# A change to a kernel

A Trainium2 kernel in raw Bass. Each change is traced through the code before it is run; then its result is given, and at the end why.

## The inputs

From the reference program:

~~~python
kernel_name = 'mk_seq_postln_d1_jaxref_r4_ce4fcf'
_drawn_inputs = setup_inputs
def setup_inputs(seed: int=0):
    np.random.seed(seed)
    _w = jnp.asarray
    def _L0_attn_setup():
        import jax, jax.numpy as jnp
        import numpy as np
        B, N, D = (2, 512, 256)
        H, FD, HD = (16, 16, 64)
        ENC = 128
        EPS = 1e-12
        RD = 4.0
        RRD = 2.0
        R2 = float(np.sqrt(2.0))
        def taylor_exp(x):
            x2 = (x[..., :, None] * x[..., None, :]).reshape(*x.shape[:-1], FD * FD) / R2
            return jnp.concatenate([jnp.ones_like(x[..., :1]), x / RRD, x2 / RD], axis=-1)
        key = jax.random.key(seed)
        ks = jax.random.split(key, 7)
        s = 1.0 / np.sqrt(D)
        x = jax.random.normal(ks[0], (B, N, D), dtype=jnp.float32)
        Wq = jax.random.normal(ks[1], (H * FD, D), dtype=jnp.float32) * s
        Wk = jax.random.normal(ks[2], (H * FD, D), dtype=jnp.float32) * s
        Wv = jax.random.normal(ks[3], (H * HD, D), dtype=jnp.float32) * s
        Wk_enc = jax.random.normal(ks[4], (H * FD, D), dtype=jnp.float32) * s
        Wv_enc = jax.random.normal(ks[5], (H * HD, D), dtype=jnp.float32) * s
        Wout = jax.random.normal(ks[6], (D, H * HD), dtype=jnp.float32) * s
        return {'x': x, 'Wq': Wq, 'Wk': Wk, 'Wv': Wv, 'Wk_enc': Wk_enc, 'Wv_enc': Wv_enc, 'Wout': Wout}
    _L0_attn_in = _L0_attn_setup()
    def _L0_ffn_setup():
        import jax, jax.numpy as jnp
        import numpy as np
        E, H, I = (8, 256, 1024)
        B, S = (4, 512)
        key = jax.random.key(seed)
        k0, k1, k2, k3 = jax.random.split(key, 4)
        s = 0.02
        return {'hidden_states': jax.random.normal(k0, (B, S, H), dtype=jnp.float32), 'w1': jax.random.normal(k1, (E, H, I), dtype=jnp.float32) * s, 'b1': jnp.zeros((E, I), dtype=jnp.float32), 'w2': jax.random.normal(k2, (E, I, H), dtype=jnp.float32) * s, 'b2': jnp.zeros((E, H), dtype=jnp.float32), 'wr': jax.random.normal(k3, (H, E), dtype=jnp.float32) * s, 'br': jnp.zeros((E,), dtype=jnp.float32)}
    _L0_ffn_in = _L0_ffn_setup()
    _d = {'L0_attn_x': _L0_attn_in['x'], 'L0_attn_Wq': _L0_attn_in['Wq'], 'L0_attn_Wk': _L0_attn_in['Wk'], 'L0_attn_Wv': _L0_attn_in['Wv'], 'L0_attn_Wk_enc': _L0_attn_in['Wk_enc'], 'L0_attn_Wv_enc': _L0_attn_in['Wv_enc'], 'L0_attn_Wout': _L0_attn_in['Wout'], 'L0_ffn_w1': _L0_ffn_in['w1'], 'L0_ffn_b1': _L0_ffn_in['b1'], 'L0_ffn_w2': _L0_ffn_in['w2'], 'L0_ffn_b2': _L0_ffn_in['b2'], 'L0_ffn_wr': _L0_ffn_in['wr'], 'L0_ffn_br': _L0_ffn_in['br']}
    _x0 = _d['L0_attn_x']
    _d['L0_attn_x'] = jax.random.normal(jax.random.fold_in(jax.random.key(seed), 1), (8, 512, 256), dtype=_x0.dtype)
    del _x0
    return _d
def setup_inputs(seed=0):
    import zlib
    import numpy as np
    out = dict(_drawn_inputs(seed))
    spreads = {'L0_ffn_b1': (0.0, 0.409), 'L0_ffn_b2': (0.0, 0.1), 'L0_ffn_br': (0.0, 0.1)}
    factors = {}
    for name, (base, spread) in spreads.items():
        noise = np.random.default_rng([zlib.crc32(name.encode()), seed]).standard_normal(out[name].shape)
        drawn = base * np.exp(spread * noise) if base else spread * noise
        out[name] = jnp.asarray(drawn.astype(out[name].dtype))
    for name, factor in factors.items():
        out[name] = (out[name] * factor).astype(out[name].dtype)
    return out
~~~

## The kernel

This version passes the check below. Parts that the changes do not touch are left out, as marked.

~~~python
from contextlib import ExitStack
import numpy as np
import concourse.bass as bass
from concourse import mybir
F32 = mybir.dt.float32
F32R = mybir.dt.float32r
BF16 = mybir.dt.bfloat16
I32 = mybir.dt.int32
ALU = mybir.AluOpType
ACT = mybir.ActivationFunctionType
AX = mybir.AxisListType
P = 128
B, N, D = 8, 512, 256
H, FD, HD = 16, 16, 64
NT = N // P
KD = D // P
PAIRS = H // 2
PM = 4
NK = N + P
E, I = 8, 1024
TOK = B * N
TT = TOK // P
IC = I // P
SLOTS = TT + E - 1
CQ = float(1.0 / (4.0 * np.sqrt(2.0)))
HALF_ROOT = float(np.sqrt(0.5))
EPS_Z, EPS_LN = 1e-12, 1e-5
SKIP = 2 * TOK
UNITS, GAPS, WIDTH = 4, 32, 1792
UNIT_BLOCKS = [[(NT, 0, 0)], [(0, 0, 0)], [(3, 384, 0), (1, 128, 128)], [(2, 256, 0)]]
UNIT_AT, UNIT_COLS = [0, 512, 1024, 1536], [512, 512, 512, 256]
FIXED, FIXES = [0, 2, 4, 6], 6
RING, ATT, INV = 4, 13, 4
V_LATE_AT = {0: 0, 1: 1, 2: 2, 3: 3, 5: 4}
QK_AT = {10: 0, 12: 1, 14: 2, 25: 3, 27: 4}
OUT_AT = {15: 0, 17: 1, 19: 2, 21: 3}
V_EARLY_AT = {16: 0, 18: 1, 20: 2, 22: 3, 24: 4}
TURN_AT, ROUTER_AT = {26: 0, 28: 1}, 30
XH_GAP, XL_GAP = 6, 7
NORM_AT = {4: 0, 5: 1, 6: 2, 8: 3, 9: 4, 10: 5, 12: 6, 13: 7}
INVERT_GAP, MOMENTS_GAP, CENTRE_GAP, RSTD_GAP = 1, 22, 24, 23
COPY_UNIT, DEN_UNIT = 0, 3
QH = N // 2
PIECES, PW = 8, 512
HI_AT = {10: 0, 13: 1, 16: 2, 19: 3, 22: 4, 25: 5, 27: 6, 29: 7}
LO_AT = {11: 0, 14: 1, 17: 2, 20: 3, 23: 4, 26: 5, 28: 6, 30: 7}
KEPT = 5
# ... lines 48 to 65 left out
PIECE_NO = piece_numbers()
def attention_and_experts(nc, xT_in, x_in, wqk_in, wv_in, wo_in, w1_in, b1_in, w2_in, b2_in, wr_in, br_in, out):
    ybuf = nc.dram_tensor("attention_rows", [TOK + 1, D], F32).ap()
    inv_rows = nc.dram_tensor("inv_rows", [H, N], F32).ap()
    k_rows = nc.dram_tensor("k_rows", [2, H, 4, FD, NK], F32).ap()
    q_rows = nc.dram_tensor("q_rows", [2, H, 4, FD, N], F32).ap()
    w_parts = nc.dram_tensor("w_parts", [E, P, 2, PIECES, PW], F32).ap()
    with ExitStack() as ctx:
        def sem(name):
            return ctx.enter_context(nc.semaphore(name))
        logits = ctx.enter_context(nc.sbuf_tensor("logits", [P, TT, E], F32))
        ident = ctx.enter_context(nc.sbuf_tensor("ident", [P, P], F32))
        tables = (
            ctx.enter_context(nc.sbuf_tensor("falling", [P, E], F32)),
            ctx.enter_context(nc.sbuf_tensor("tile_starts", [P, TT], F32)),
            ctx.enter_context(nc.sbuf_tensor("count128", [P, P], F32)),
            ctx.enter_context(nc.sbuf_tensor("before", [P, P], BF16)),
            ctx.enter_context(nc.sbuf_tensor("ones", [P, P], BF16)),
            ctx.enter_context(nc.sbuf_tensor("ones32", [P, TT], F32)),
# ... lines 85 to 88 left out
def attention(nc, sem, xT_in, x_in, wqk_in, wv_in, wo_in, wr_in, br_in, ybuf, inv_rows, k_rows, q_rows,
              w1_in, w2_in, w_parts, logits, ident, tables):
    falling, tile_starts, count128, before, ones, ones32 = tables
    with ExitStack() as ctx:
        def sb(name, shape, dt=F32):
            return ctx.enter_context(nc.sbuf_tensor(name, shape, dt))
        def ps(name, shape):
            return ctx.enter_context(nc.psum_tensor(name, shape, F32))
# ... lines 97 to 154 left out
        STEPS = 2 * NT
# ... lines 156 to 158 left out
        def staged(n):
            return att[:, 8 + n, :] if n < 3 else att[:, 2 * (n - 3):2 * (n - 3) + 2, :]
        def out_bank(t):
            return slot[t // 2][:, t % 2, 0:D]
        def nth(b, kind, i):
            return PIECE_NO[b, kind, i]
# ... lines 165 to 167 left out
            def load_x(b):
                if b > 0:
                    sp.wait_ge(x_split, 2 * b)
                if b > 1:
                    for r in range(2):
                        sp.wait_ge(low_out[r], 16 * (b - 1) * PIECES // 2)
                sp.dma_start(xT[:, :, :], xT_in[b]).then_inc(xT_loaded, 16)
            def load_rows(b):
                if b > 0:
                    sp.wait_ge(y_stored, 16 * b)
                    sp.wait_ge(piece_full, nth(b - 1, "turn", 1) + 1)
                sp.dma_start(y[:, :, :], x_in[b]).then_inc(y_loaded, 16)
# ... lines 180 to 184 left out
                def low_made(i):
                    if b == 0:
                        sp.wait_ge(first_low, i + 1)
                    else:
                        sp.wait_ge(piece_read, nth(b, "qk", i) + 1)
# ... lines 190 to 223 left out
            def load_inverse(b, g):
                n = b * PAIRS // 2 + g
                if n >= INV // 2:
                    sp.wait_ge(normalised, 2 * (n - INV // 2 + 1))
                at = 2 * n % INV
                sp.wait_ge(inv_out, 64 * (b + 1))
                for s in range(2):
                    rows = inv_rows[PAIRS * s + 2 * g:PAIRS * s + 2 * g + 2, :]
                    sp.dma_start(inv[HD * s:HD * s + HD, at:at + 2, :],
                                 rows.partition_broadcast(HD)).then_inc(inv_loaded[n % (INV // 2)], 16)
            def store_rows(b):
                sp.wait_ge(y_ready, NT * (b + 1))
                sp.dma_start(ybuf[1:TOK + 1, :].rearrange("(b t p) d -> b p t d", p=P, t=NT)[b],
                             y[:, :, :]).then_inc(y_stored, 16)
# ... lines 238 to 248 left out
            def store_part(b, j):
                n = b * PIECES + j
                sp.wait_ge(part_high, n + 1)
                sp.dma_start(w_parts[b, :, 0, j, :], part_h[:, :].bitcast(F32)).then_inc(high_out, 16)
                sp.wait_ge(part_low, n + 1)
                sp.dma_start(w_parts[b, :, 1, j, :], xT[:, j % 2, :]).then_inc(low_out[j % 2], 16)
# ... lines 255 to 360 left out
            def deviation(b):
                pool.wait_ge(y_step, STEPS * (b + 1))
                pool.tensor_tensor(rstd[:, :], mv[:, :, 1], eps[:, :].to_broadcast([P, NT]),
                                   ALU.add).then_inc(rstd_step, 1)
                pool.wait_ge(rstd_step, 2 * b + 1)
                pool.tensor_tensor(rstd[:, :], rstd[:, :], minus_half[:, :].to_broadcast([P, NT]),
                                   ALU.pow).then_inc(rstd_step, 1)
# ... lines 368 to 379 left out
            def square(n, u):
                at, cols = UNIT_AT[u], UNIT_COLS[u]
                act.wait_ge(scored, UNITS * n + u + 1)
                if n >= 2:
                    act.wait_ge(den_full, n - 1)
                act.activation(w[:, n % 2, :, at:at + cols], slot[u % 2][:, :, 0:cols], ACT.Square,
                               bias=HALF_ROOT).then_inc(squared, 1)
            def add_half(n):
                act.wait_ge(squared, UNITS * n + 1)
                act.activation(w[:, n % 2, :, 0:N], w[:, n % 2, :, 0:N], ACT.Identity, bias=0.5).then_inc(enc_ready, 1)
            def copy_first(t):
                act.wait_ge(first_full, 5 + t + 1)
                act.activation(values[:, t, 0:512], first_bank[5 + t], ACT.Copy).then_inc(first_copied, 1)
            def copy_values(b, c, t):
                act.wait_ge(piece_full, nth(b, "v", 5 * c + t) + 1)
                act.activation(values[:, t, 512 * c:512 * c + 512], piece[:, :], ACT.Copy).then_inc(piece_read, 1)
# ... lines 396 to 406 left out
            def part_high_of(b, j):
                n = b * PIECES + j
                act.wait_ge(part_in[j % 2], 16 * (n // 2 + 1))
                if n > 0:
                    act.wait_ge(high_out, 16 * n)
                    act.wait_ge(part_low, n)
                act.activation(part_h[:, :], xT[:, j % 2, :], ACT.Copy).then_inc(part_high, 1)
            def split_x_high(b):
                act.wait_ge(xT_loaded, 16 * (b + 1))
                act.wait_ge(piece_full, nth(b - 1, "v", 9) + 1)
                act.activation(xh[:, :, :], xT[:, :, :], ACT.Copy).then_inc(x_split, 1)
            def copy_turned(b, k):
                act.wait_ge(piece_full, nth(b, "turn", k) + 1)
                bank = osum[1] if b == B - 1 and k == 1 else piece
                act.activation(yT[:, 4 * k:4 * k + 4, :], bank[:, :].rearrange("p (t n) -> p t n", n=P),
                               ACT.Copy).then_inc(piece_read, 1)
            def copy_att(n):
                act.wait_ge(weighed, UNITS * (n + 1))
                if n == 0:
                    act.wait_ge(w_split, 22)
                if n >= ATT:
                    act.wait_ge(piece_full, nth((n - ATT) // PAIRS, "out", NT - 1) + 1)
                act.activation(att[:, n % ATT, :], osum[n % 2][:, :], ACT.Copy).then_inc(att_copied, 1)
            def copy_den(b):
                act.wait_ge(den_full, PAIRS * (b + 1))
                if b > 0:
                    act.wait_ge(inv_out, 64 * b)
                else:
                    act.wait_ge(small_loaded, 64)
                act.activation(den_sb[:, :], den[:, 0:QH], ACT.Identity, bias=EPS_Z).then_inc(den_copied, 1)
# ... lines 437 to 473 left out
            def split_qk(n):
                hi, lo = (t[:, n, :, :].rearrange("p k n -> p (k n)") for t in (wqk_h, wqk_l))
                dve.wait_ge(w_loaded[n], 16)
                dve.tensor_copy(hi, staged(n)).then_inc(w_split, 1)
                dve.wait_ge(w_split, 2 * n + 1)
                dve.tensor_tensor(lo, staged(n), hi.bitcast(F32), ALU.subtract).then_inc(w_split, 1)
            def split_v(c, n):
                hi, lo = (t[:, n // 2, n % 2, 512 * c:512 * c + 512] for t in (wv_h, wv_l))
                src = staged(3 + n)[:, c, :]
                dve.wait_ge(w_loaded[3 + n], 16)
                dve.tensor_copy(hi, src).then_inc(w_split, 1)
                dve.wait_ge(w_split, 6 + 2 * (4 * c + n) + 1)
                dve.tensor_tensor(lo, src, hi.bitcast(F32), ALU.subtract).then_inc(w_split, 1)
            def split_x_low(b):
                dve.wait_ge(xT_loaded, 16 * (b + 1))
                dve.wait_ge(x_split, 2 * b + 1)
                dve.tensor_tensor(xl[:, :, :], xT[:, :, :], xh[:, :, :].bitcast(F32), ALU.subtract).then_inc(x_split, 1)
            def part_low_of(b, j):
                dve.wait_ge(part_high, b * PIECES + j + 1)
                dve.tensor_tensor(xT[:, j % 2, :].bitcast(F32R), xT[:, j % 2, :], part_h[:, :].bitcast(F32),
                                  ALU.subtract).then_inc(part_low, 1)
            def low_qk(b, i):
                dve.wait_ge(qk_hi, 5 * b + i + 1)
                hi = (qh[:, 0, :], kh[:, 0, 0:N], kh[:, :, N:NK], qh[:, 1, :], kh[:, 1, 0:N])[i]
                dst = (ql[:, 0, :], kl[:, 0, 0:N], kl[:, :, N:NK], ql[:, 1, :], kl[:, 1, 0:N])[i]
                bank = first_bank[i] if b == 0 else piece[:, :]
                src = bank[:, 0:2 * P].rearrange("p (m n) -> p m n", m=2) if i == 2 else bank
                dve.scalar_tensor_tensor(dst, src, CQ if i in (0, 3) else 1.0, hi.bitcast(F32), ALU.mult,
                                         ALU.subtract).then_inc(first_low if b == 0 else piece_read, 1)
            def finish_weights(n, u):
                src = w[:, n % 2, :, UNIT_AT[u]:UNIT_AT[u] + UNIT_COLS[u]]
                cut = (0, P, 2 * P, P)[u]
                dve.wait_ge(squared, UNITS * n + u + 1)
                if cut:
                    dve.scalar_tensor_tensor(src[:, :, 0:cut], src[:, :, 0:cut], 0.5,
                                             mask[:, 0:cut].unsqueeze(1).to_broadcast([P, 2, cut]), ALU.add,
                                             ALU.mult).then_inc(w_ready, 1)
                dve.tensor_scalar(src[:, :, cut:], src[:, :, cut:], 0.5, None, ALU.add).then_inc(w_ready, 1)
            def invert(b):
                dve.wait_ge(den_copied, b + 1)
                dve.reciprocal(den_sb[:, :], den_sb[:, :]).then_inc(inverted, 1)
            def normalise(n):
                dve.wait_ge(inv_loaded[n // 2 % (INV // 2)], 32 * (n // INV + 1))
                dve.wait_ge(att_copied, n + 1)
                dve.tensor_tensor(att[:, n % ATT, :], att[:, n % ATT, :], inv[:, n % INV, :],
                                  ALU.mult).then_inc(normalised, 1)
            def pick(p):
                if p == 0:
                    dve.wait_ge(inverted, B)
                    dve.wait_ge(paired, 1)
                dve.tensor_scalar(inv[:, p // 2, QH * (p % 2):QH * (p % 2) + QH], den_sb[:, :], of_pair[:, p:p + 1],
                                  None, ALU.mult).then_inc(picked, 1)
            def normalise_last(p):
                n = (B - 1) * PAIRS + p
                dve.wait_ge(spread, p + 1)
                dve.wait_ge(att_copied, n + 1)
                dve.tensor_tensor(att[:, n % ATT, :], att[:, n % ATT, :], spread_bank[p % 2][:, :],
                                  ALU.mult).then_inc(normalised, 1)
            def residual_last(t):
                dve.wait_ge(out_full, t + 1)
                if t == 0:
                    dve.wait_ge(y_loaded, 16 * B)
                dve.tensor_tensor(y[:, t, :], out_bank(t), y[:, t, :], ALU.add).then_inc(out_read, 1)
                dve.wait_ge(out_read, t + 1)
                dve.bn_stats(stats[:, t, :], y[:, t, :]).then_inc(y_step, 1)
            def residual(b, t):
                dve.wait_ge(piece_full, nth(b, "out", t) + 1)
                dve.wait_ge(y_loaded, 16 * (b + 1))
                dve.tensor_tensor(y[:, t, :], piece[:, 0:D], y[:, t, :], ALU.add).then_inc(piece_read, 1)
                dve.wait_ge(piece_read, nth(b, "out", t) + 1)
                dve.bn_stats(stats[:, t, :], y[:, t, :]).then_inc(y_step, 1)
            def moments(b):
                dve.wait_ge(y_step, STEPS * b + NT)
                for t in range(NT):
                    dve.bn_aggr(mv[:, t, :], stats[:, t, :]).then_inc(y_step, 1)
            def centre(b):
                dve.wait_ge(rstd_step, 2 * b + 2)
                for t in range(NT):
                    dve.tensor_scalar(y[:, t, :], y[:, t, :], mv[:, t, 0:1], rstd[:, t:t + 1], ALU.subtract,
                                      ALU.mult).then_inc(y_ready, 1)
            def logits_of(b):
                dve.wait_ge(piece_full, nth(b, "router", 0) + 1)
                dve.tensor_tensor(logits[:, bass.ts(b, NT), :], piece[:, 0:NT * E].rearrange("p (t e) -> p t e", e=E),
                                  br[:, :].unsqueeze(1).to_broadcast([P, NT, E]), ALU.add).then_inc(piece_read, 1)
# ... lines 558 to 614 left out
            def three(dst, wh, wl, vh, vl):
                parts = [(wh, vh), (wh, vl), (wl, vh)]
                for n, (a, k) in enumerate((a, k) for a in range(3) for k in range(KD)):
                    last = pe.matmul(dst, parts[a][0](k), parts[a][1](k), start=(n == 0), stop=(n == 3 * KD - 1),
                                     skip_group_check=True)
                return last
            def take_piece(b, kind, i):
                if nth(b, kind, i) > 0:
                    pe.wait_ge(piece_read, nth(b, kind, i))
            def project_qk(b, i):
                which, ms, cols = ((0, (0,), N), (1, (0,), N), (2, (0, 1), P), (0, (1,), N), (1, (1,), N))[i]
                if b > 0:
                    take_piece(b, "qk", i)
                if i == 0:
                    pe.wait_ge(x_split, 2 * (b + 1))
                if b == 0:
                    pe.wait_ge(w_split, 2 * (which + 1))
                bank = first_bank[i] if b == 0 else piece[:, :]
                for n, m in enumerate(ms):
                    last = three(bank[:, n * cols:(n + 1) * cols],
                                 lambda k: wqk_h[:, which, k, m * P:m * P + P],
                                 lambda k: wqk_l[:, which, k, m * P:m * P + P],
                                 lambda k: xh[:, k, 0:cols], lambda k: xl[:, k, 0:cols])
                last.then_inc(first_full if b == 0 else piece_full, 1)
            def project_values(b, c, t):
                enc = int(t == NT)
                a, cols = 0 if enc else t * P, slice(512 * c, 512 * c + 512)
                first = b == 0 and c == 0
                if not first:
                    take_piece(b, "v", 5 * c + t)
                elif t == 3:
                    pe.wait_ge(first_low, 5)
                elif t == 4:
                    pe.wait_ge(first_copied, 1)
                if b == 0:
                    pe.wait_ge(w_split, (10, 14, 18, 22)[2 * c + enc])
                last = three(first_bank[5 + t] if first else piece[:, :], lambda k: xh[:, k, a:a + P], lambda k: xl[:, k, a:a + P],
                             lambda k: wv_h[:, enc, k, cols], lambda k: wv_l[:, enc, k, cols])
                last.then_inc(first_full if first else piece_full, 1)
            def output(b, t):
                take_piece(b, "out", t)
                if t == 0:
                    pe.wait_ge(normalised, PAIRS * (b + 1))
                    if b == 0:
                        pe.wait_ge(small_loaded, 64)
                for p in range(PAIRS):
                    last = pe.matmul(piece[:, 0:D], att[:, (b * PAIRS + p) % ATT, t * P:t * P + P], wo[:, p, :],
                                     start=(p == 0), stop=(p == PAIRS - 1))
                last.then_inc(piece_full, 1)
            def spread_inverse(p):
                pe.wait_ge(picked, p + 1)
                if p == 0:
                    pe.wait_ge(att_copied, (B - 1) * PAIRS + PAIRS - 1)
                if p >= 2:
                    pe.wait_ge(normalised, (B - 1) * PAIRS + p - 1)
                for c in range(2):
                    cols = spread_bank[p % 2][:, :].rearrange("p (t c n) -> p t c n", c=2, n=64)[:, :, c, :]
                    last = pe.matmul(cols, of_group[:, c, :],
                                     inv[:, p // 2, QH * (p % 2):QH * (p % 2) + QH], start=True, stop=True)
                last.then_inc(spread, 1)
            def output_last(p):
                n = (B - 1) * PAIRS + p
                pe.wait_ge(normalised, n + 1)
                if p == 0:
                    pe.wait_ge(squared, UNITS * PAIRS * B)
                for t in range(NT):
                    last = pe.matmul(out_bank(t), att[:, n % ATT, t * P:t * P + P], wo[:, p, :], start=(p == 0),
                                     stop=(p == PAIRS - 1), skip_group_check=True)
                    if p == PAIRS - 1:
                        last.then_inc(out_full, 1)
            def turn_rows(b, k):
                bank = osum[1] if b == B - 1 and k == 1 else piece
                if bank is piece:
                    take_piece(b, "turn", k)
                else:
                    pe.wait_ge(att_copied, B * PAIRS)
                if k == 0:
                    pe.wait_ge(y_ready, NT * (b + 1))
                for n in range(4):
                    t, c = 2 * k + n // KD, n % KD
                    last = pe.transpose(bank[:, n * P:n * P + P], y[:, t, c * P:c * P + P], ident[:, :])
                last.then_inc(piece_full, 1)
            def router(b):
                take_piece(b, "router", 0)
                for t in range(NT):
                    for k in range(KD):
                        last = pe.matmul(piece[:, t * E:(t + 1) * E], yT[:, t * KD + k, :], wr[:, k, :],
                                         start=(k == 0), stop=(k == KD - 1), skip_group_check=True)
                last.then_inc(piece_full, 1)
            def scores(n, u):
                if u == 0:
                    pe.wait_ge(op_ready[n // 2 % 2], 32 * (n // RING + 1))
                if n == 0 and u < 2:
                    pe.wait_ge(first_low, 2 * u + 2)
                if UNITS * n + u >= 2:
                    pe.wait_ge(squared, UNITS * n + u - 1)
                for j, q0, col in UNIT_BLOCKS[u]:
                    for s in range(2):
                        last = pe.matmul(slot[u % 2][:, s, col:col + N - q0],
                                         kop[HD * s:HD * s + HD, n % RING, j * P:j * P + P],
                                         qop[HD * s:HD * s + HD, n % RING, q0:N], start=True, stop=True,
                                         skip_group_check=True)
                last.then_inc(scored, 1)
            def weigh(n, u):
                p = n % PAIRS
                if u == 0:
                    pe.wait_ge(enc_ready, n + 1)
                else:
                    pe.wait_ge(w_ready, FIXES * n + FIXED[u])
                if u == 0 and n >= 2:
                    pe.wait_ge(att_copied, n - 1)
                if u == 0 and n == 0:
                    pe.wait_ge(first_copied, 5)
                elif u == 0 and p % 4 == 0:
                    pe.wait_ge(piece_read, nth(n // PAIRS, "v", 9 if p else 4) + 1)
                for j, q0, col in UNIT_BLOCKS[u]:
                    for s in range(2):
                        h, at = 2 * p + s, UNIT_AT[u] + col
                        last = pe.matmul(osum[n % 2][HD * s:HD * s + HD, q0:N], values[:, j, h * HD:h * HD + HD],
                                         w[:, n % 2, s, at:at + N - q0], start=(u == 0), stop=(u == UNITS - 1),
                                         skip_group_check=True)
                last.then_inc(weighed, 1)
            def denominators(n):
                b, p = n // PAIRS, n % PAIRS
                pe.wait_ge(wsummed, 2 * n + 2)
                if p == 0 and b > 0:
                    pe.wait_ge(den_copied, b)
                summands = [(0, lambda s: wsum[:, n % 2, s, :]), (2, lambda s: w[:, n % 2, s, 3 * N:WIDTH]),
                            (3, lambda s: w[:, n % 2, s, 2 * N:2 * N + P])]
                for k, (t0, src) in enumerate(summands):
                    for s in range(2):
                        for c in range(2):
                            at = 32 * (2 * s + c)
                            last = pe.matmul(den[at:at + 32, 64 * t0:QH], onehot[:, 31 - p:63 - p],
                                             src(s).rearrange("p (t c n) -> p t c n", c=2, n=64)[:, :, c, :],
                                             start=(p == 0 and k == 0), stop=(p == PAIRS - 1 and k == 2),
                                             tile_position=(0, at), skip_group_check=True)
                last.then_inc(den_full, 1)
            for i in range(5):
                project_qk(0, i)
            for t in range(NT + 1):
                project_values(0, 0, t)
            pe.wait_ge(consts, 5)
            for u in range(UNITS):
                scores(0, u)
            for b in range(B):
                for g in range(GAPS):
                    n, u = b * PAIRS + g // UNITS, g % UNITS
                    if n + 1 < B * PAIRS:
                        scores(n + 1, u)
                    weigh(n, u)
                    if u == DEN_UNIT:
                        denominators(n)
                    if g in V_LATE_AT:
                        project_values(b, 1, V_LATE_AT[g])
                    if b + 1 < B and g in QK_AT:
                        project_qk(b + 1, QK_AT[g])
                    if b > 0 and g in OUT_AT:
                        output(b - 1, OUT_AT[g])
                    if b + 1 < B and g in V_EARLY_AT:
                        project_values(b + 1, 0, V_EARLY_AT[g])
                    if b > 0 and g in TURN_AT:
                        turn_rows(b - 1, TURN_AT[g])
                    if b > 0 and g == ROUTER_AT:
                        router(b - 1)
            spread_inverse(0)
            for p in range(PAIRS):
                if p + 1 < PAIRS:
                    spread_inverse(p + 1)
                output_last(p)
            turn_rows(B - 1, 0)
            turn_rows(B - 1, 1)
            router(B - 1)
def experts(nc, sem, w_parts, b1_in, b2_in, ybuf, logits, ident, tables, out):
    with ExitStack() as ctx:
        def sb(name, shape, dt=F32):
            return ctx.enter_context(nc.sbuf_tensor(name, shape, dt))
        def ps(name, shape):
            return ctx.enter_context(nc.psum_tensor(name, shape, F32))
        kept = sb("kept", [P, KEPT, 2, PIECES * PW], F32R)
        b1 = sb("b1", [P, E * IC])
        b2 = sb("b2", [P, E * D])
        row_index = sb("row_index", [P, SLOTS], I32)
        out_index = sb("out_index", [P, SLOTS], I32)
        gates = sb("gates", [P, SLOTS])
        expert_of = sb("expert_of", [P, SLOTS], I32)
        place_of = sb("place_of", [P, SLOTS], I32)
        slots_to = sb("slots_to", [P, E], I32)
        w_seq = sem("expert_weights")
        table_loaded = sem("table_loaded")
        w_sem = [sem("expert_loaded0"), sem("expert_loaded1")]
        routed = sem("routed")
        with ExitStack() as inner:
            route(nc, inner, sem, w_seq, table_loaded, w_sem, routed, kept, b1, b2, w_parts, b1_in, b2_in,
                  logits, tables, row_index, out_index, gates, expert_of, place_of, slots_to)
        run_experts(nc, ctx, sem, w_seq, kept, b1, b2, row_index, out_index, gates, expert_of, place_of, slots_to,
                    ybuf, ident, out, w_sem, w_parts)
EVEN = SLOTS + SLOTS % 2
CODED = 8
LOADED_EARLY = 2
def load_expert(sp, e, kept, w_parts, w_sem):
    half = PIECES * PW // 2
    for c in range(2):
        sp.dma_start(kept[:, e % KEPT, :, c * half:c * half + half].bitcast(F32),
                     w_parts[e, :, :, c * PIECES // 2:(c + 1) * PIECES // 2, :].rearrange("p a j n -> p a (j n)"))\
            .then_inc(w_sem[e % 2], 16)
def route(nc, ctx, sem, w_seq, table_loaded, w_sem, routed, kept, b1, b2, w_parts, b1_in, b2_in,
          logits, tables, row_index, out_index, gates, expert_of, place_of, slots_to):
    falling, tile_starts, count128, before, ones, ones32 = tables
    def sb(name, shape, dt=F32):
        return ctx.enter_context(nc.sbuf_tensor(name, shape, dt))
    def ps(name, shape):
        return ctx.enter_context(nc.psum_tensor(name, shape, F32))
    token1 = sb("token1", [P, TT])
    top = sb("top", [P, TT])
    second = sb("second", [P, TT])
    key = sb("key", [P, TT, E])
    hot = sb("hot", [P, TT, E], BF16)
    rest = sb("rest", [P, TT, E])
    gate = sb("gate", [P, TT])
    gate_h, gate_l = sb("gate_h", [P, TT], F32R), sb("gate_l", [P, TT], F32R)
    kmax = sb("kmax", [P, TT])
    cum = sb("cum", [P, E, TT])
    more = sb("more", [P, E, TT])
    used = sb("used", [P, E])
    last_slot = sb("last_slot", [P, E])
    first_row = sb("first_row", [P, E])
    place = sb("place", [P, TT, E])
    pos = sb("pos", [P, TT])
    pos_i = sb("pos_i", [P, TT], I32)
    slot_i = sb("slot_i", [P, TT], I32)
    row_i = sb("row_i", [P, TT], I32)
    slot_f = sb("slot_f", [P, TT])
    row_f = sb("row_f", [P, TT])
    in_slot = sb("in_slot", [P, TT, EVEN])
    carried = sb("carried", [P, TT, 3, EVEN], F32R)
    in_row = kept[:, KEPT - 1, 0, :].rearrange("p (t n) -> p t n", n=P)
    passed = sb("passed", [P, SLOTS, E - 1])
    expert_f = sb("expert_f", [P, SLOTS])
    index_f = sb("index_f", [P, SLOTS])
    empty = sb("empty", [P, SLOTS])
    ranks = ps("ranks", [P, TT * E])
    totals = ps("totals", [P, TT * E])
    found = ps("found", [P, 3 * EVEN])
    made = sem("route_consts")
    step = sem("route_step")
    counted = sem("counted")
    exp_in, exp_out = sem("exp_in"), sem("exp_out")
    placed = sem("placed")
    found_all = sem("found_all")
    block = ctx.enter_context(nc.Block())
    @block.sync
    def _(sp):
        sp.dma_start(b1[:, :], b1_in).then_inc(table_loaded, 16)
        sp.dma_start(b2[:, :], b2_in.partition_broadcast(P)).then_inc(table_loaded, 16)
        for e in range(LOADED_EARLY):
            load_expert(sp, e, kept, w_parts, w_sem)
        sp.wait_ge(table_loaded, 32)
    @block.gpsimd
    def _(pool):
        pool.iota(token1[:, :], [[P, TT]], base=1, channel_multiplier=1,
                  allow_small_or_imprecise_dtypes=True).then_inc(made, 1)
    @block.scalar
    def _(act):
        act.wait_ge(exp_in, 1)
        act.activation(gate[:, :], second[:, :], ACT.Exp).then_inc(exp_out, 1)
    @block.tensor
    def _(pe):
        pe.wait_ge(counted, 1)
        flat = hot[:, :, :].rearrange("p t e -> p (t e)")
        pe.matmul(ranks[:, :], before[:, :], flat, start=True, stop=True)
        pe.matmul(totals[:, :], ones[:, :], flat, start=True, stop=True).then_inc(counted, 1)
        for t in range(TT):
            if t % (TT // CODED) == 0:
                pe.wait_ge(placed, t // (TT // CODED) + 1)
            last = pe.matmul(found[:, :], in_row[:, t, :], carried[:, t, :, :].rearrange("p a s -> p (a s)"),
                             start=(t == 0), stop=(t == TT - 1))
        last.then_inc(found_all, 1)
    @block.vector
    def _(dve):
        n = [0]
        def after(op):
            n[0] += 1
            op.then_inc(step, 1)
            dve.wait_ge(step, n[0])
        def over_e(ap):
            return ap.unsqueeze(2).to_broadcast([P, TT, E])
        def over_t(ap):
            return ap.unsqueeze(1).to_broadcast([P, TT, E])
        after(dve.tensor_reduce(top[:, :], logits[:, :, :], AX.X, ALU.max))
        after(dve.tensor_tensor(key[:, :, :], logits[:, :, :], over_e(top[:, :]), ALU.is_ge))
        after(dve.tensor_tensor(key[:, :, :], key[:, :, :], over_t(falling[:, :]), ALU.mult))
        after(dve.tensor_reduce(kmax[:, :], key[:, :, :], AX.X, ALU.max))
        after(dve.tensor_tensor(hot[:, :, :], over_t(falling[:, :]), over_e(kmax[:, :]), ALU.is_equal))
        dve.sem_inc(counted, 1)
        after(dve.scalar_tensor_tensor(rest[:, :, :], hot[:, :, :], -3.0e38, logits[:, :, :], ALU.mult, ALU.add))
        after(dve.tensor_reduce(second[:, :], rest[:, :, :], AX.X, ALU.max))
        after(dve.tensor_tensor(second[:, :], second[:, :], top[:, :], ALU.subtract))
        dve.sem_inc(exp_in, 1)
        dve.wait_ge(counted, 2)
        by_tile = totals[:, :].rearrange("p (t e) -> p t e", e=E)
        for e in range(E):
            op = dve.tensor_tensor_scan(cum[:, e, :], ones32[:, :], by_tile[:, :, e], 0.0, ALU.mult, ALU.add)
            if e < E - 1:
                n[0] += 1
                op.then_inc(step, 1)
        after(op)
        after(dve.tensor_tensor(more[:, :, :], cum[:, :, TT - 1:TT].to_broadcast([P, E, TT]),
                                tile_starts[:, :].unsqueeze(1).to_broadcast([P, E, TT]), ALU.is_gt))
        after(dve.tensor_reduce(used[:, :], more[:, :, :], AX.X, ALU.add))
        after(dve.tensor_scalar(used[:, :], used[:, :], 1.0, None, ALU.max))
        after(dve.tensor_tensor_scan(last_slot[:, :], ones32[:, 0:E], used[:, :], 0.0, ALU.mult, ALU.add))
        after(dve.tensor_tensor(first_row[:, :], last_slot[:, :], used[:, :], ALU.subtract))
        after(dve.tensor_scalar(first_row[:, :], first_row[:, :], float(P), None, ALU.mult))
        after(dve.tensor_tensor(place[:, :, :], cum[:, :, :].rearrange("p e t -> p t e"), by_tile, ALU.subtract))
        after(dve.tensor_tensor(place[:, :, :], place[:, :, :], ranks[:, :].rearrange("p (t e) -> p t e", e=E),
                                ALU.add))
        after(dve.tensor_tensor(place[:, :, :], place[:, :, :], over_t(first_row[:, :]), ALU.add))
        after(dve.tensor_tensor(place[:, :, :], place[:, :, :], hot[:, :, :], ALU.mult))
        after(dve.tensor_reduce(pos[:, :], place[:, :, :], AX.X, ALU.add))
        after(dve.tensor_copy(pos_i[:, :], pos[:, :]))
        after(dve.tensor_scalar(slot_i[:, :], pos_i[:, :], 7, None, ALU.logical_shift_right))
        after(dve.tensor_scalar(row_i[:, :], pos_i[:, :], P - 1, None, ALU.bitwise_and))
        after(dve.tensor_copy(slot_f[:, :], slot_i[:, :]))
        after(dve.tensor_copy(row_f[:, :], row_i[:, :]))
        after(dve.tensor_tensor(in_slot[:, :, :], count128[:, 0:EVEN].unsqueeze(1).to_broadcast([P, TT, EVEN]),
                                slot_f[:, :].unsqueeze(2).to_broadcast([P, TT, EVEN]), ALU.is_equal))
        dve.wait_ge(exp_out, 1)
        after(dve.tensor_scalar(gate[:, :], gate[:, :], 1.0, None, ALU.add))
        after(dve.reciprocal(gate[:, :], gate[:, :]))
        after(dve.tensor_copy(gate_h[:, :], gate[:, :]))
        after(dve.tensor_tensor(gate_l[:, :], gate[:, :], gate_h[:, :].bitcast(F32), ALU.subtract))
        dve.wait_ge(made, 1)
        for k, value in enumerate((token1[:, :], gate_h[:, :].bitcast(F32), gate_l[:, :].bitcast(F32))):
            after(dve.tensor_tensor(carried[:, :, k, :], in_slot[:, :, :],
                                    value.unsqueeze(2).to_broadcast([P, TT, EVEN]), ALU.mult))
        for c in range(CODED):
            n_t = TT // CODED
            tiles = slice(c * n_t, (c + 1) * n_t)
            dve.tensor_tensor(in_row[:, tiles, :], count128[:, :].unsqueeze(1).to_broadcast([P, n_t, P]),
                              row_f[:, tiles].unsqueeze(2).to_broadcast([P, n_t, P]),
                              ALU.is_equal).then_inc(placed, 1)
        after(dve.tensor_tensor(passed[:, :, :], count128[:, 0:SLOTS].unsqueeze(2).to_broadcast([P, SLOTS, E - 1]),
                                last_slot[:, 0:E - 1].unsqueeze(1).to_broadcast([P, SLOTS, E - 1]), ALU.is_ge))
        after(dve.tensor_reduce(expert_f[:, :], passed[:, :, :], AX.X, ALU.add))
        after(dve.tensor_copy(expert_of[:, :], expert_f[:, :]))
        after(dve.tensor_scalar(index_f[:, :], expert_f[:, :], float(KEPT), float(-KEPT), ALU.is_ge, ALU.mult))
        after(dve.tensor_tensor(index_f[:, :], index_f[:, :], expert_f[:, :], ALU.add))
        after(dve.tensor_copy(place_of[:, :], index_f[:, :]))
        after(dve.tensor_copy(slots_to[:, :], last_slot[:, :]))
        dve.wait_ge(found_all, 1)
        after(dve.tensor_copy(row_index[:, :], found[:, 0:SLOTS]))
        after(dve.tensor_copy(gates[:, :], found[:, EVEN:EVEN + SLOTS]))
        after(dve.tensor_tensor(gates[:, :], gates[:, :], found[:, 2 * EVEN:2 * EVEN + SLOTS], ALU.add))
        after(dve.tensor_scalar(empty[:, :], found[:, 0:SLOTS], 0.0, float(SKIP + 1), ALU.is_equal, ALU.mult))
        after(dve.scalar_tensor_tensor(index_f[:, :], found[:, 0:SLOTS], -1.0, empty[:, :], ALU.add, ALU.add))
        after(dve.tensor_copy(out_index[:, :], index_f[:, :]))
        dve.sem_inc(routed, 1)
def run_experts(nc, ctx, sem, w_seq, kept, b1, b2, row_index, out_index, gates, expert_of, place_of, slots_to,
                ybuf, ident, out, w_sem, w_parts):
    RING = 4
    UNROLL = 4
    PEELED = 3
    def sb(name, shape, dt=F32):
        return ctx.enter_context(nc.sbuf_tensor(name, shape, dt))
    def ps(name, shape):
        return ctx.enter_context(nc.psum_tensor(name, shape, F32))
    rows = sb("rows", [P, RING, D])
    rows_col = sb("rows_col", [P, RING], I32)
    out_col = sb("out_col", [P, 2], I32)
    rowsT_h, rowsT_l = sb("rowsT_h", [P, 2, KD, P], F32R), sb("rowsT_l", [P, 2, KD, P], F32R)
    inner = sb("inner", [P, 2, I])
    active = sb("active", [P, IC, P])
    active_h, active_l = sb("active_h", [P, IC, P], F32R), sb("active_l", [P, IC, P], F32R)
    result = sb("result", [P, 2, D])
    centred = sb("centred", [P, 2, D])
    final = sb("final", [P, 2, D])
    stats = sb("e_stats", [P, 2, 6])
    mv = sb("e_mv", [P, 2, 2])
    rs = sb("e_rs", [P, 2])
    eps = sb("eps", [P, 1])
    minus_half = sb("minus_half", [P, 1])
    turned = ps("turned", [P, KD * P])
    up = ps("up", [P, I])
    upT = ps("upT", [P, I])
    down = [ps("down0", [P, D]), ps("down1", [P, D])]
    gathered = [sem(f"gathered{i}") for i in range(RING)]
    indexed, ready_consts = sem("indexed"), sem("loop_consts")
    turned_full, rowsT_ready = sem("turned_full"), sem("rowsT_ready")
    up_full, inner_ready = sem("up_full"), sem("inner_ready")
    upT_full, active_ready = sem("upT_full"), sem("active_ready")
    rows_high, active_made, active_high = sem("rows_high"), sem("active_made"), sem("active_high")
    down_full, down_read = sem("down_full"), sem("down_read")
    norm_step, final_step = sem("norm_step"), sem("final_step")
    scattered = [sem("scattered0"), sem("scattered1")]
    passed, dve_passed = sem("loop_passed"), sem("loop_dve_passed")
    NORM = 4
    FINAL = 4
    def steps(eng, body):
        for s in range(PEELED):
            body(s, s)
        loops = (SLOTS - PEELED - 1) // UNROLL
        with eng.Fori(0, loops) as i:
            for j in range(UNROLL):
                body(i * UNROLL + (PEELED + j), PEELED + j)
        for s in range(PEELED + loops * UNROLL, SLOTS):
            body(s, s)
    def expert(eng, s):
        return eng.value_load(expert_of[0:1, bass.ds(s, 1)], min_val=0, max_val=E - 1)
    block = ctx.enter_context(nc.Block())
    @block.sync
    def _(sp):
        for e in range(E):
            sp.wait_ge(w_sem[e % 2], 32 * (e // 2 + 1))
            sp.sem_inc(w_seq, 1)
            ahead = e + LOADED_EARLY
            if KEPT <= ahead < E:
                done = sp.value_load(slots_to[0:1, ahead - KEPT:ahead - KEPT + 1], min_val=1, max_val=SLOTS)
                sp.wait_ge(down_full, done)
            if ahead < E:
                load_expert(sp, ahead, kept, w_parts, w_sem)
    @block.gpsimd
    def _(pool):
        pool.memset(eps[:, :], EPS_LN).then_inc(ready_consts, 1)
        pool.memset(minus_half[:, :], -0.5).then_inc(ready_consts, 1)
        pool.wait_ge(ready_consts, 2)
        def gather(s, k):
            pool.tensor_copy(rows_col[:, k % RING:k % RING + 1], row_index[:, bass.ds(s, 1)]).then_inc(indexed, 1)
            pool.wait_ge(indexed, s + 1)
            pool.sem_inc(passed, 1)
            pool.indirect_dma_start(rows[:, k % RING, :], None, ybuf[:, :],
                                    bass.IndirectOffsetOnAxis(ap=rows_col[:, k % RING:k % RING + 1], axis=0))\
                .then_inc(gathered[k % RING], 16)
        def finish(s, k):
            p = k % 2
            if not (isinstance(s, int) and s < 2):
                pool.wait_ge(scattered[p], (s - p) * 8)
                pool.sem_inc(passed, 1)
            pool.tensor_copy(out_col[:, p:p + 1], out_index[:, bass.ds(s, 1)]).then_inc(final_step, 1)
            pool.wait_ge(norm_step, s * NORM + NORM)
            pool.tensor_tensor(rs[:, p:p + 1], mv[:, p, 1:2], eps[:, :], ALU.add).then_inc(final_step, 1)
            pool.wait_ge(final_step, s * FINAL + 2)
            pool.tensor_tensor(rs[:, p:p + 1], rs[:, p:p + 1], minus_half[:, :], ALU.pow).then_inc(final_step, 1)
            pool.wait_ge(final_step, s * FINAL + 3)
            pool.tensor_tensor(final[:, p, :], centred[:, p, :], rs[:, p:p + 1].to_broadcast([P, D]),
                               ALU.mult).then_inc(final_step, 1)
            pool.wait_ge(final_step, s * FINAL + 4)
            pool.sem_inc(passed, 1)
            pool.indirect_dma_start(out, bass.IndirectOffsetOnAxis(ap=out_col[:, p:p + 1], axis=0), final[:, p, :],
                                    None, bounds_check=TOK - 1, oob_is_err=False).then_inc(scattered[p], 16)
        for s in range(3):
            gather(s, s)
        finish(0, 0)
        gather(3, 3)
        with pool.Fori(0, (SLOTS - 7) // UNROLL) as i:
            for j in range(UNROLL):
                gather(i * UNROLL + (4 + j), 4 + j)
                finish(i * UNROLL + (1 + j), 1 + j)
        for s in range(SLOTS - 6, SLOTS):
            if s + 3 < SLOTS:
                gather(s + 3, s + 3)
            finish(s, s)
        for p in range(2):
            pool.wait_ge(scattered[p], 16 * ((SLOTS + 1 - p) // 2))
    @block.scalar
    def _(act):
        def turn(s, k):
            e = expert(act, s)
            act.wait_ge(w_seq, e + 1)
            act.wait_ge(turned_full, s + 1)
            if not (isinstance(s, int) and s < 2):
                act.wait_ge(up_full, s - 1)
            act.activation(rowsT_h[:, k % 2, :, :], turned[:, :].rearrange("p (k n) -> p k n", k=KD),
                           ACT.Copy).then_inc(rows_high, 1)
        def body(s, k):
            if not (isinstance(s, int) and s == SLOTS - 1):
                turn(s + 1, k + 1)
            e = expert(act, s)
            act.wait_ge(upT_full, s + 1)
            if not (isinstance(s, int) and s == 0):
                act.wait_ge(active_ready, s * 2)
            for half in range(2):
                for c in range(half * IC // 2, (half + 1) * IC // 2):
                    last = act.activation(active[:, c, :], upT[:, c * P:(c + 1) * P], ACT.Gelu,
                                          bias=b1[:, bass.ds(e * IC + c, 1)])
                last.then_inc(active_made, 1)
                act.wait_ge(active_made, s * 2 + half + 1)
                cs = slice(half * IC // 2, (half + 1) * IC // 2)
                act.activation(active_h[:, cs, :], active[:, cs, :], ACT.Copy).then_inc(active_high, 1)
        turn(0, 0)
        steps(act, body)
    @block.vector
    def _(dve):
        def residual(s, k):
            p = k % 2
            e = expert(dve, s)
            dve.wait_ge(down_full, s + 1)
            if not (isinstance(s, int) and s < 2):
                dve.wait_ge(final_step, s * FINAL - FINAL)
            dve.tensor_tensor(result[:, p, :], down[p][:, :], b2[:, bass.ds(e * D, D)], ALU.add).then_inc(down_read, 1)
            dve.wait_ge(down_read, s + 1)
            dve.scalar_tensor_tensor(result[:, p, :], result[:, p, :], gates[:, bass.ds(s, 1)], rows[:, k % RING, :],
                                     ALU.mult, ALU.add).then_inc(norm_step, 1)
            dve.wait_ge(norm_step, s * NORM + 1)
            dve.bn_stats(stats[:, p, :], result[:, p, :]).then_inc(norm_step, 1)
            dve.wait_ge(norm_step, s * NORM + 2)
            dve.sem_inc(dve_passed, 1)
            dve.bn_aggr(mv[:, p, :], stats[:, p, :]).then_inc(norm_step, 1)
            dve.wait_ge(norm_step, s * NORM + 3)
            dve.tensor_scalar(centred[:, p, :], result[:, p, :], mv[:, p, 0:1], None,
                              ALU.subtract).then_inc(norm_step, 1)
        def rows_low(s, k):
            dve.wait_ge(rows_high, s + 1)
            dve.tensor_tensor(rowsT_l[:, k % 2, :, :], turned[:, :].rearrange("p (k n) -> p k n", k=KD),
                              rowsT_h[:, k % 2, :, :].bitcast(F32), ALU.subtract).then_inc(rowsT_ready, 1)
        def body(s, k):
            dve.wait_ge(up_full, s + 1)
            if not (isinstance(s, int) and s < 2):
                dve.wait_ge(upT_full, s - 1)
            dve.tensor_copy(inner[:, k % 2, :], up[:, :]).then_inc(inner_ready, 1)
            if not (isinstance(s, int) and s == SLOTS - 1):
                rows_low(s + 1, k + 1)
            if not (isinstance(s, int) and s == 0):
                residual(s - 1, k - 1)
            for half in range(2):
                cs = slice(half * IC // 2, (half + 1) * IC // 2)
                dve.wait_ge(active_high, s * 2 + half + 1)
                dve.tensor_tensor(active_l[:, cs, :], active[:, cs, :], active_h[:, cs, :].bitcast(F32),
                                  ALU.subtract).then_inc(active_ready, 1)
        rows_low(0, 0)
        steps(dve, body)
        residual(SLOTS - 1, SLOTS - 1)
    @block.tensor
    def _(pe):
        def turn(s, k):
            pe.wait_ge(gathered[k % RING], (s - k % RING) * (16 // RING) + 16)
            if not (isinstance(s, int) and s == 0):
                pe.wait_ge(rowsT_ready, s)
            for c in range(KD):
                last = pe.transpose(turned[:, c * P:(c + 1) * P], rows[:, k % RING, c * P:(c + 1) * P], ident[:, :])
            last.then_inc(turned_full, 1)
        def place(s):
            return pe.value_load(place_of[0:1, bass.ds(s, 1)], min_val=0, max_val=KEPT - 1)
        def weights(r, part, at, cols):
            return kept[:, bass.ds(r, 1), part, at:at + cols].rearrange("p o n -> p (o n)")
        def second(s, k):
            r = place(s)
            if not (isinstance(s, int) and s < 2):
                pe.wait_ge(down_read, s - 1)
            for c in range(IC):
                if c % (IC // 2) == 0:
                    pe.wait_ge(active_ready, s * 2 + 2 * c // IC + 1)
                for n, (a, part) in enumerate(((active_h, 0), (active_h, 1), (active_l, 0))):
                    last = pe.matmul(down[k % 2][:, :], a[:, c, :], weights(r, part, KD * I + c * D, D),
                                     start=(c == 0 and n == 0), stop=(c == IC - 1 and n == 2))
            last.then_inc(down_full, 1)
        def body(s, k):
            r = place(s)
            pe.wait_ge(rowsT_ready, s + 1)
            if not (isinstance(s, int) and s == 0):
                pe.wait_ge(inner_ready, s)
            for h in range(I // 512):
                for n, (a, part) in enumerate(((rowsT_h, 0), (rowsT_h, 1), (rowsT_l, 0))):
                    for c in range(KD):
                        last = pe.matmul(up[:, h * 512:(h + 1) * 512], a[:, k % 2, c, :],
                                         weights(r, part, c * I + h * 512, 512), start=(n == 0 and c == 0),
                                         stop=(n == 2 and c == KD - 1))
            last.then_inc(up_full, 1)
            if not (isinstance(s, int) and s == SLOTS - 1):
                turn(s + 1, k + 1)
            if not (isinstance(s, int) and s == 0):
                second(s - 1, k - 1)
            pe.wait_ge(inner_ready, s + 1)
            for c in range(IC):
                last = pe.transpose(upT[:, c * P:(c + 1) * P], inner[:, k % 2, c * P:(c + 1) * P], ident[:, :])
            last.then_inc(upT_full, 1)
        turn(0, 0)
        steps(pe, body)
        second(SLOTS - 1, SLOTS - 1)
_OUT = (B, N, D)
def kernel(**inputs):
    import numpy as _np
    import concourse.bacc as _bacc
    from concourse.bass_utils import run_bass_kernel_spmd as _run
    a = {k: _np.asarray(v) for k, v in inputs.items()}
    x = a["L0_attn_x"]
    def by_row(w):
        return w.T.reshape(KD, P, w.shape[0]).transpose(1, 0, 2)
    wqk = _np.stack([by_row(a[n]) for n in ("L0_attn_Wq", "L0_attn_Wk", "L0_attn_Wk_enc")], 1).reshape(P, 3, KD * D)
    wv = _np.stack([by_row(a[n]) for n in ("L0_attn_Wv", "L0_attn_Wv_enc")], 1).reshape(P, 2 * KD, I)
    arrays = {
        "xT": x.transpose(0, 2, 1).reshape(B, KD, P, N).transpose(0, 2, 1, 3),
        "x": x.reshape(B, NT, P, D).transpose(0, 2, 1, 3),
        "wqk": wqk,
# ... lines 1209 to 1219 left out
    args = [nc.dram_tensor(k, v.shape, mybir.dt.from_np(v.dtype), kind="ExternalInput").ap() for k, v in arrays.items()]
    out = nc.dram_tensor("out", _OUT, F32, kind="ExternalOutput").ap()
# ... lines 1222 to 1225 left out
~~~

## The check

Each version is built for the chip and then run in the instruction-level simulator with its race detector on. The run must end, and the outputs must be finite and agree with the reference within bounds. A version can fail by a data race, a semaphore race, a deadlock, NaN or inf, wrong values, a read of memory that it has not written, or a refusal by the build. The simulator fills memory that was never written with NaN and refuses most reads of bytes that still belong to an earlier tile.

## Change 1, to the kernel above

~~~diff
--- before.py
+++ after.py
@@ -802,7 +802,7 @@
         slots_to = sb("slots_to", [P, E], I32)
         w_seq = sem("expert_weights")
         table_loaded = sem("table_loaded")
-        w_sem = [sem("expert_loaded0"), sem("expert_loaded1")]
+        w_sem = [sem(f"expert_loaded{e}") for e in range(E)]
         routed = sem("routed")
         with ExitStack() as inner:
             route(nc, inner, sem, w_seq, table_loaded, w_sem, routed, kept, b1, b2, w_parts, b1_in, b2_in,
@@ -811,13 +811,13 @@
                     ybuf, ident, out, w_sem, w_parts)
 EVEN = SLOTS + SLOTS % 2
 CODED = 8
-LOADED_EARLY = 2
+LOADED_EARLY = 4
 def load_expert(sp, e, kept, w_parts, w_sem):
     half = PIECES * PW // 2
     for c in range(2):
         sp.dma_start(kept[:, e % KEPT, :, c * half:c * half + half].bitcast(F32),
                      w_parts[e, :, :, c * PIECES // 2:(c + 1) * PIECES // 2, :].rearrange("p a j n -> p a (j n)"))\
-            .then_inc(w_sem[e % 2], 16)
+            .then_inc(w_sem[e], 16)
 def route(nc, ctx, sem, w_seq, table_loaded, w_sem, routed, kept, b1, b2, w_parts, b1_in, b2_in,
           logits, tables, row_index, out_index, gates, expert_of, place_of, slots_to):
     falling, tile_starts, count128, before, ones, ones32 = tables
@@ -1025,7 +1025,7 @@
     @block.sync
     def _(sp):
         for e in range(E):
-            sp.wait_ge(w_sem[e % 2], 32 * (e // 2 + 1))
+            sp.wait_ge(w_sem[e], 32)
             sp.sem_inc(w_seq, 1)
             ahead = e + LOADED_EARLY
             if KEPT <= ahead < E:
~~~

### Trace

1. The hunks in order.
   - `w_sem` becomes a list of E = 8 semaphores instead of two.
   - `LOADED_EARLY` goes from 2 to 4.
   - `load_expert` increments `w_sem[e]` instead of `w_sem[e % 2]`; its destination `kept[:, e % KEPT]` stays, with KEPT = 5.
   - The sync loop of `run_experts` waits `w_sem[e] >= 32` instead of the running count; `ahead` is now e + 4.

2. Semaphore counts. Each `load_expert(e)` issues two DMAs of 16, so `w_sem[e]` ends at 32, and it is incremented by no other expert. The wait for 32 is met only by both DMAs in full. The Trainium skill's DMA page says only the full increment means the data landed, and that shared semaphores between in-flight DMAs are hazardous; one semaphore per expert meets that. All 8 are met: early loads e = 0..3, then ahead = 4..7 from loop trips 0..3.

3. Semaphore number. Six more are allocated. The chip has 256 per NeuronCore. The experts' scope holds w_seq, table_loaded, 8 loads, routed, and about 25 in `run_experts`. Attention's semaphores come from a `sem` closing over the outer context; its many names lie in partly omitted lines, but a visible count (piece_full, piece_read, y_*, w_loaded[n], and so on) is several dozen, perhaps 70 to 90. The sum stays below the 256 on the core, of which some are reserved.

4. Slot reuse in `run_experts`. Trip e = 0: ahead = 4, `KEPT <= 4` false, so expert 4 loads into place 4 with no wait on down_full. Trip 1: ahead = 5, waits down_full ≥ `slots_to[0]`, loads place 0. Trip 2: ahead 6, slots_to[1], place 1. Trip 3: ahead 7, slots_to[2], place 2. Trips 4..7 load nothing. `slots_to[e]` is last_slot, the cumulative slots through expert e, so down_full at that count means all of expert e's matmuls are done.

5. Do early loads overwrite something in `route`? `in_row = kept[:, KEPT - 1, 0, :]`, which is place 4. The early loads are e = 0..3, places 0..3. None touches place 4. Viewed in bytes, place 4 part 0 is separate from place 3 parts 0 and 1. So `in_row` stays intact during `route`.

6. Place 4 is then loaded at trip 0 of `run_experts`. Its last reader in `route` is the `found` matmul; vector waits `found_all` before its end, and the `nc.Block()` of `route` is entered in the inner context and closes before `run_experts` opens its own. The load of expert 4 therefore follows the matmuls. Before the change it was issued at trip 2, also after the block; the boundary is what orders both.

7. Does the early load read w_parts before it is written? The attention block's stores to `w_parts[b]` for b = 0..7 are issued there with `high_out` and `low_out`. Experts 2 and 3 used to be loaded after `route`; now they load in it. Are stores for experts 2, 3 complete? Load x for b > 1 waits `low_out[r] >= 16*(b-1)*PIECES//2`, that is, expert b-2's low stores, so experts up to 5 are covered before b = 7. For highs, `part_high_of` waits `high_out >= 16*n`. Expert 3's highs precede later parts. Sync is one queue whose waits hold the issue, so expert 2 and 3 stores landed during attention.

8. Is `w_seq` still sound? Increments follow by e in order on sync, each after both halves. ACT `turn` waits `w_seq >= e + 1`, PE is ordered through rowsT_ready. Sync inc of trip 4 needs expert 4 loaded, yet it stands behind trip 3's `down_full >= slots_to[2]`.

9. Deadlock test. At trip 1 sync waits down_full ≥ slots_to[0] after it has raised w_seq to 2. Expert 0 slots need w_seq 1. PE's `second(s-1)` runs in body s, after `body` of slot s, which needs rowsT_ready s+1. For the last slot of expert 0, s0 = slots_to[0]-1, `second(s0)` runs in body s0+1, whose slot belongs to expert 1 and needs w_seq ≥ 2: raised. But body s0+1 also calls PE `turn(s0+2)` before `second`; that is PE transposing gathered rows, needing rowsT_ready ≥ s0+2, not w_seq of s0+2.

10. Could slot s0+2 be expert 2, and block the DVE or ACT? `used` is at least 1, so expert 1 may have one slot. ACT order: body(s0) calls turn(s0+1) (needs w_seq 2), then gelu of s0, raising active_high of s0. DVE body(s0) then makes active_ready for s0, after rows_low(s0+1). PE `second(s0)` needs active_ready(s0), and body(s0+1) needs rowsT_ready s0+2, inner_ready s0+1: all available. ACT body(s0+1) stalls in turn(s0+2) on w_seq 3, but nothing `second(s0)` needs comes after it. In `second(s0)`, down_read ≥ s0-1 comes from residual(s0-2), in DVE body(s0-1). No cycle.

11. Trips 2 and 3 repeat this one expert on: waiting for expert 1 with w_seq 3, expert 2 with w_seq 4. PE's next body belongs to an expert already counted. No cycle.

12. Queue and end of `route`. Sync ends on `table_loaded >= 32` only; loads 0..3 may be in flight across the block, but go to `kept`, allocated outside `inner`, and their waiters come later. The remaining risk is the reuse wait of step 10, closed by ACT's `turn(s + 1, k + 1)` needing no more than w_seq of e + 2. The forecast is a pass.

Verdict before the run: it passes the check (chance of passing: 88 in 100).

### Result

The version passed the check. It also gave the right result on a Trainium2 chip.

## Why change 1 passed

A near version failed with a semaphore race:

~~~text
SemaphoreRace: SP (I-8953) waits for semaphore $157 expert_loaded0 >= 32, which can be met by SP (I-8756) (incremented it to 16), SP (I-8757) (incremented it to 32) and also by SP (I-8760) (incremented it to 48), SP (I-8761) (incremented it to 64): on hardware the wait may pass after either.
~~~

From that version to this one:

~~~diff
--- before.py
+++ after.py
@@ -803,5 +803,5 @@
         w_seq = sem("expert_weights")
         table_loaded = sem("table_loaded")
-        w_sem = [sem("expert_loaded0"), sem("expert_loaded1")]
+        w_sem = [sem(f"expert_loaded{e}") for e in range(E)]
         routed = sem("routed")
         with ExitStack() as inner:
@@ -818,5 +818,5 @@
         sp.dma_start(kept[:, e % KEPT, :, c * half:c * half + half].bitcast(F32),
                      w_parts[e, :, :, c * PIECES // 2:(c + 1) * PIECES // 2, :].rearrange("p a j n -> p a (j n)"))\
-            .then_inc(w_sem[e % 2], 16)
+            .then_inc(w_sem[e], 16)
 def route(nc, ctx, sem, w_seq, table_loaded, w_sem, routed, kept, b1, b2, w_parts, b1_in, b2_in,
           logits, tables, row_index, out_index, gates, expert_of, place_of, slots_to):
@@ -1026,5 +1026,5 @@
     def _(sp):
         for e in range(E):
-            sp.wait_ge(w_sem[e % 2], 32 * (e // 2 + 1))
+            sp.wait_ge(w_sem[e], 32)
             sp.sem_inc(w_seq, 1)
             ahead = e + LOADED_EARLY
~~~

With `LOADED_EARLY = 4`, `route` issues the loads of experts 0 to 3 before any weight wait. The place most easily broken is therefore the completion count. `.then_inc(w_sem[e], 16)` gives each expert its own semaphore; its two DMAs are the only increments, so `sp.wait_ge(w_sem[e], 32)` passes only when both have finished.

The near version kept `w_sem[e % 2]` with the same early loads. The loads of experts 0 and 2, which both raise `expert_loaded0`, were then issued before its first wait. The message shows this: I-8756 and I-8757 take it to 16 and 32, I-8760 and I-8761 to 48 and 64, and the wait for 32 (I-8953) may pass after either pair. The DMA skill page gives the rule: two in-flight DMAs sharing a semaphore can fill the count while the first is unfinished.

In the original kernel `LOADED_EARLY = 2` protected the pair: expert e + 2 was loaded only after the wait on expert e.

Four early loads also leave `in_row`, in `kept[:, KEPT - 1, 0, :]`, alone: they use places 0 to 3. Place 4 is loaded in `run_experts`, after `route`'s block. Places 0 to 2 are reused behind `sp.wait_ge(down_full, done)`.

The trace in hindsight. Step 2 decided it: one semaphore per expert, two increments of 16, a wait for 32. Steps 5 and 6 closed the overlap with `in_row`, and steps 9 to 11 the `down_full` cycle. No step's conclusion is false, but the count in step 3 is incomplete: it leaves out the seven semaphores that `route` makes (`made`, `step`, `counted`, `exp_in`, `exp_out`, `placed`, `found_all`). Step 3 also rested on a guess for attention's semaphores, "perhaps 70 to 90"; the near message numbers `expert_loaded0` as $157, and the pass shows that the extra six fit. Step 7 leaned on left-out code for when `load_x` and `store_part` are called; the pass settles for the simulator that the early reads of `w_parts` are ordered, and the chip run gave the right result.

To carry over. When more loads are issued before the first wait on them, check that no two loads in flight share a completion semaphore on which a wait names less than their total, and that the destinations of the earlier loads are not still scratch space such as `in_row`.
